# A change to a kernel

A Trainium2 kernel in raw Bass. Each change is traced through the code before it is run; then its result is given, and at the end why.

## The inputs

From the reference program:

~~~python
kernel_name = 'mk_recurrent_d1_jaxref_r8_4fe92c'
~~~

The reference program's inputs, by name, type and shape:

~~~text
L0_attn_x: float32 [8, 512, 128]
L0_attn_uv_w: float32 [128, 256]
L0_attn_o_w: float32 [128, 128]
L0_attn_rpe_pos_w: float32 [1, 32]
L0_attn_rpe_ln_w: float32 [3, 32]
L0_attn_rpe_ln_b: float32 [3, 32]
L0_attn_rpe_fc_w: float32 [3, 32, 32]
L0_attn_rpe_out_ln_w: float32 [32]
L0_attn_rpe_out_ln_b: float32 [32]
L0_attn_rpe_out_w: float32 [32, 128]
L0_ffn_W1: float32 [8, 128, 512]
L0_ffn_b1: float32 [8, 512]
L0_ffn_W2: float32 [8, 512, 128]
L0_ffn_b2: float32 [8, 128]
L0_ffn_Wr: float32 [128, 8]
L0_ffn_br: float32 [8]
L0_ffn_gamma: float32 [128]
L0_ffn_beta: float32 [128]
~~~

## The kernel

This version passes the check below. Parts that the changes do not touch are left out, as marked.

~~~python
from contextlib import ExitStack
import numpy as np
import concourse.bass as bass
from concourse import mybir
ALU = mybir.AluOpType
ACT = mybir.ActivationFunctionType
AX = mybir.AxisListType.X
F32 = mybir.dt.float32
F32R = mybir.dt.float32r
U32 = mybir.dt.uint32
P = 128
B, S, D = 8, 512, 128
E, F, TOPK = 8, 512, 2
R, L = 32, 3
NT = S // P
NC = S // 2 // P
KC = S // P
LC = S // P
FC = F // P
RG = P // R
PW = 2 * S // RG
GB = 4
HT = TOPK * FC
EPS = 1e-5
GAMMA = 0.99
LAYER_AT = [4, 7, 10, 12]
STEPS = B + 5
ROUTER_AT = B
VARIANCE_AT, ROOT_AT, LAGS_AT = 0, 2, 4
SPECTRUM_AT = [6, 7, 8, 9]
FORTH_AT = [11, 13, 15, 17, 30, 32, 34, 36]
BACK_AT = [20, 22, 24, 26, 39, 43, 47, 63]
YT_AT = [14, 18, 25, 33, 41, 49, 57]
S_AT = [23, 25, 28, 31, 42, 47, 54, 63]
TANH_AT = [20, 24, 30, 38, 45, 53, 61]
SPLIT_FROM = 5
def in_order(at):
    return [job for _, job in sorted((tile, (kind, first + n)) for (kind, first), tiles in at.items()
                                     for n, tile in enumerate(tiles))]
DVE_JOBS = in_order({
    ("w2", 0): [-1, 3, 12.5, 20.6, 29, 37, 44.9, 53],
    ("eps", L): [0.5], ("spread", L): [1], ("layer", L): [2],
    ("split", 2): [0, 0.1, 18.5, 19.2, 20.5, 22.5],
    ("products", 0): [11.1, 13, 15, 17, 30, 32, 34, 36],
    ("conv", 0): [21.6, 23.6, 25.6, 27.6, 40.9, 44.9, 48.9, 65],
    ("sum", 0): [14.5, 18, 25.5, 33.5, 41.5, 49.5, 57.5, 64.5],
    ("norm", 0): [15.6, 19.5, 26.5, 34.5, 42.3, 50.3, 58.3, 66],
    ("result", 0): [24.4, 26.7, 31, 38.5, 45.9, 56, 62.9, 70],
    ("h", HT * SPLIT_FROM): [n - 0.8 for n in range(HT * SPLIT_FROM, HT * B)]})
POOL_JOBS = in_order({
    ("w1", 0): [-2, 1.5, 8, 16, 24, 32, 40, 48],
    ("cs", 0): [-1], ("layer", L): [0.5],
    ("fold", 4): [1.6, 1.7, 19.4, 20],
    ("spectrum", 0): [11, 13, 15, 17.5, 30, 32, 34, 36.5],
    ("root", 0): [14.8, 18.2, 25.6, 33.1, 41, 49, 57, 64],
    ("affine", 0): [15.7, 19.2, 26.6, 34.6, 42, 50, 58, 65]})
STORES = [[], [], [], [0, 1], [2, 3], [4], [5], [6, 7]]
RELOADS = [[0, 1, 2, 3], [], [], [4, 5], [6, 7], [], [], []]
def shape_tables():
    k = (np.arange(S) + 0.5) * (2 * np.pi / (2 * S))
    n = S / 2 - 0.5 - np.arange(S // 2)
    cs = np.stack([np.cos(np.outer(n, k)), np.sin(np.outer(n, k))])
    fwd = cs.reshape(2, NC, P, S).transpose(2, 1, 0, 3)
    inv = cs.transpose(2, 0, 1).reshape(KC, P, 2, S // 2).transpose(1, 0, 2, 3)
    lag = np.arange(S)
    decay = GAMMA ** lag / S * np.where(lag == 0, 0.5, 1.0)
    al = np.stack([np.cos(np.outer(lag, k)), -np.sin(np.outer(lag, k))]) * decay[None, :, None]
    al = al.reshape(2, LC, P, S).transpose(2, 1, 0, 3)
    same = np.kron(np.eye(RG), np.ones((R, R)))
    sign = np.zeros((P, 4))
    for g, (even, odd) in enumerate([(0, 1), (2, 3), (0, 1), (2, 3)]):
        sign[g * R:(g + 1) * R, even] = 1
        sign[g * R:(g + 1) * R, odd] = 1 if g < 2 else -1
    c128 = np.concatenate([np.eye(P), same, sign], axis=1)
    rep = np.tile(np.eye(R), (1, RG))
    half = np.arange(PW)
    pos = np.stack([half, half + PW, -half, -half - PW])
    mask4 = np.kron(np.eye(RG), np.ones((1, R)))
    c4 = np.concatenate([pos, mask4], axis=1)
    c8 = np.concatenate([np.tile(np.arange(E), (B, 1)), np.eye(B), np.ones((B, P))], axis=1)
    f = np.float32
    c32 = np.zeros((R, P + PW + P))
    c32[:, 0:P] = rep
    c32[0:RG, P:] = c4
    wide = np.zeros((P, c128.shape[1] + c8.shape[1]))
    wide[:, 0:c128.shape[1]] = c128
    wide[0:B, c128.shape[1]:] = c8
    return {"fwd": fwd.reshape(P, -1).astype(f), "inv": inv.reshape(P, -1).astype(f),
            "lag": al.reshape(P, -1).astype(f), "c128": wide.astype(f), "c32": c32.astype(f)}
def build(nc, x, uv_w, o_w, pos_w, ln_w, ln_b, fc_w, out_ln_w, out_ln_b, out_w,
          W1, b1, W2, b2, Wr, br, gamma, beta, t_fwd, t_inv, t_lag, t_c128, t_c32, out):
    with ExitStack() as ctx:
        def sb(name, shape, dt=F32):
            return ctx.enter_context(nc.sbuf_tensor(name, shape, dt))
        def sem(name):
            return ctx.enter_context(nc.semaphore(name))
        NX = NR = 4
# ... lines 98 to 101 left out
        uT = sb("uT", [P, B, S])
        vt = sb("vt", [P, GB, 2, NC, D])
        pm = sb("pm", [P, 2, 2, NC, D])
        pm_hi = sb("pm_hi", [P, 2, NC, GB, D], F32R)
        pm_lo = sb("pm_lo", [P, 2, NC, GB, D], F32R)
        Y = sb("Y", [P, KC, 2, GB, D])
        prod = sb("prod", [P, 4, GB, D])
        A_sb = sb("A_sb", [P, KC, 2, D])
        cs_hi = sb("cs_hi", [P, NC, 2, S], F32R)
# ... lines 111 to 116 left out
        NH = 4
        h_ring = sb("h_ring", [P, NH, S])
        O_sb = sb("O_sb", [P, 2, S // 2])
        conv = sb("conv", [P, S])
        NY = 3
        yT = sb("yT", [P, NY, S])
# ... lines 123 to 159 left out
        minus_half = sb("minus_half", [P, 8])
        root = sb("root", [P, 8])
        layer_var = sb("layer_var", [P, 8])
        layer_r = sb("layer_r", [P, 8])
        def flat(t):
            return t.rearrange("p a b -> p (a b)")
# ... lines 166 to 168 left out
        uvw = O_sb[:].rearrange("p a i -> p (a i)")[:, 0:2 * D]
        b1_sb = conv[0:E, :]
        c32 = yT[:].rearrange("p a s -> p (a s)")[0:R, 0:P + PW + P]
        act, sq = flat(zb[:, 0])[:, 0:PW], flat(zb[:, 0])[:, PW:2 * PW]
# ... lines 173 to 192 left out
        bank = [ctx.enter_context(nc.psum_tensor(f"bank{n}", [P, 512], F32)) for n in range(8)]
        T_PS = bank[0:2] + bank[6:8]
        H_PS = bank[0:2]
        U_PS = OUT_PS = bank[2]
        V_PS = EO_PS = bank[3]
        R_PS = S_PS = bank[4]
        Q_PS = YT_PS = bank[5]
        RT_PS, PICK_PS = bank[0:2]
        A_PS = V_RI = bank[6:8]
# ... lines 202 to 247 left out
        def bcast(ap, shape):
            return ap.broadcast_to(list(shape))
        @block.sync
        def _(sp):
            def load_x(n):
                if n >= NX and n < B:
                    sp.wait_ge(xn_done, n - NX + 1)
                sp.dma_start(x_ring[:, n % NX], x_v[n]).then_inc(x_in[n % NX], 16)
            def reload_x(b):
                if b >= NX:
                    sp.wait_ge(out_done[b % NX], 16)
                sp.dma_start(x_ring[:, b % NX], x_v[b]).then_inc(x_in[b % NX], 16)
# ... lines 260 to 273 left out
            def fetch_w1(b):
                if b >= 1:
                    sp.wait_ge(w1_split, TOPK * b)
                for j in range(TOPK):
                    chosen[b, j] = sp.value_load(idx[b:b + 1, j:j + 1], min_val=0, max_val=E - 1)
                    sp.dma_start(w1_raw[:, j, :], W1[bass.ds(chosen[b, j], 1), :, :]
                                 .rearrange("e d f -> d (e f)")).then_inc(w1_in, 16)
            def fetch_w2(b):
                if b >= 2:
                    sp.wait_ge(w2_mm, HT * (b - 1))
                for j in range(TOPK):
                    e = sp.value_load(idx[b:b + 1, j:j + 1], min_val=0, max_val=E - 1)
                    sp.dma_start(w2_s[:, b % 2, j], w2_v[bass.ds(e, 1), :, :, :]
                                 .rearrange("e p c d -> p (e c) d")).then_inc(w2_in[b % 2], 16)
# ... lines 288 to 311 left out
        def _(act_e):
            for dst, src in ((c128[:], t_c128),):
                act_e.dma_start(dst, src).then_inc(consts_in, 16)
            for dst, src in ((c32, t_c32), (l0, pos_w.rearrange("a r -> (a r)").partition_broadcast(RG)),
                             (rows8[0:L], ln_w), (rows8[L:2 * L], ln_b),
                             (rows8[2 * L:2 * L + 1], out_ln_w.unsqueeze(0)),
                             (rows8[2 * L + 1:2 * L + 2], out_ln_b.unsqueeze(0)),
                             (fcow[:, 0:L * R].rearrange("f (l j) -> f l j", l=L),
                              fc_w.rearrange("l f j -> f l j")),
                             (fcow[:, L * R:L * R + D], out_w)):
                act_e.dma_start(dst, src).then_inc(rpe_in, 16)
            def xn_hi(b):
                act_e.wait_ge(xT_ps, b + 1)
                nc.scalar.activation(xT_hi[:, b, :], T_PS[b % NR][:], ACT.Copy,
                                     accum_out=xsum[:, b:b + 1]).then_inc(xhi_done, 1)
            def xn_hi_reversed(b):
                if b >= NR:
                    act_e.wait_ge(v_ps, b - NR + 1)
                nc.scalar.activation(xR_hi[:, b % NR], T_PS[b % NR][:, S - 1:S // 2 - 1:-1],
                                     ACT.Copy).then_inc(xrev_done, 1)
            def layer_square(n):
                act_e.wait_ge(hc_ps, n + 1)
                nc.scalar.activation(sq, R_PS[:, 0:PW], ACT.Square).then_inc(sq_done, 1)
                nc.scalar.activation(hc, R_PS[:, 0:PW], ACT.Copy).then_inc(hc_done, 1)
            def layer_silu(n):
                scale, bias = (n, L + n) if n < L else (2 * L, 2 * L + 1)
                act_e.wait_ge(nrm_done, n + 1)
                nc.scalar.activation(act, nrm, ACT.Silu, bias=lnT[:, bias:bias + 1],
                                     scale=lnT[:, scale:scale + 1]).then_inc(act_done, 1)
            def router_exponentials():
                act_e.wait_ge(nmax_done, 1)
                nc.scalar.activation(ex[:], logit[:], ACT.Exp, bias=nmax,
                                     accum_out=esum).then_inc(exp_done, 1)
                act_e.wait_ge(gap_done, 1)
                nc.scalar.activation(e1, gap, ACT.Exp).then_inc(exp2_done, 1)
            def silu_uv(b):
                act_e.wait_ge(u_ps, b + 1)
                nc.scalar.activation(uT[:, b, :], U_PS[:], ACT.Silu).then_inc(u_done, 1)
                act_e.wait_ge(v_ps, b + 1)
                if b >= GB:
                    act_e.wait_ge(pm_done, b - GB + 1)
                nc.scalar.activation(vt[:, b % GB].rearrange("p r c d -> p (r c d)"), V_PS[:],
                                     ACT.Silu).then_inc(v_done, 1)
            for b in range(STEPS):
                if 4 <= b < B + 4:
                    xn_hi_reversed(b - 4)
                if b - 1 in LAYER_AT:
                    layer_square(LAYER_AT.index(b - 1))
                if b == ROUTER_AT + 1:
                    router_exponentials()
                if 5 <= b < B + 5:
                    silu_uv(b - 5)
                if 1 <= b <= B:
                    xn_hi(b - 1)
                if b - 2 in LAYER_AT:
                    layer_silu(LAYER_AT.index(b - 2))
                if b == STEPS - 3:
                    act_e.wait_ge(cs_in, 16)
                    nc.scalar.activation(cs_hi[:].rearrange("p c r k -> p (c r k)"), cs_raw,
                                         ACT.Copy).then_inc(cs_hi_done, 1)
            def lag_rows():
                act_e.wait_ge(teto_ps, 1)
                for n in range(2):
                    nc.scalar.activation(teto[:, n].rearrange("p q d -> p (q d)"),
                                         A_PS[n][:], ACT.Copy).then_inc(teto_done, 1)
            def filter_read():
                act_e.wait_ge(A_ps, 1)
                for m in range(2):
                    nc.scalar.activation(A_sb[:, 2 * m:2 * m + 2].rearrange("p a r d -> p (a r d)"),
                                         A_PS[m][:], ACT.Copy).then_inc(A_done, 1)
            def w1_upper(b):
                act_e.wait_ge(w1_in, 16 * TOPK * (b + 1))
                if b == 1:
                    act_e.wait_ge(v_ps, B)
                if b >= 2:
                    act_e.wait_ge(h_ps, HT * (b - 1))
                for j in range(TOPK):
                    nc.scalar.activation(w1_hi[:, b % 2, j], w1_raw[:, j], ACT.Copy).then_inc(w1_hi_done, 1)
            def gelu(n):
                b, j, c = n // HT, n % HT // FC, n % FC
                act_e.wait_ge(h_ps, n + 1)
                if n >= NH:
                    act_e.wait_ge(w2_mm, n - NH + 1)
                nc.scalar.activation(h_ring[:, n % NH], H_PS[n % 2][:], ACT.Gelu,
                                     bias=b1_sel[:, c, j, b:b + 1]).then_inc(h_done, 1)
                if b >= SPLIT_FROM:
                    if n == HT * SPLIT_FROM:
                        act_e.wait_ge(vim_ps, KC * B // GB)
                    nc.scalar.activation(h_hi[:, n % NH], H_PS[n % 2][:], ACT.Gelu,
                                         bias=b1_sel[:, c, j, b:b + 1]).then_inc(h_hi_done, 1)
            def experts_out(b):
                act_e.wait_ge(w2_mm, HT * (b + 1))
                if b >= NY:
                    act_e.wait_ge(y_ps, b - NY + 1)
                nc.scalar.activation(yT[:, b % NY], OUT_PS[:], ACT.Identity,
                                     bias=b2_mix[:, b:b + 1]).then_inc(yT_done, 1)
            def odd_part(b):
                act_e.wait_ge(eo_ps, b + 1)
                if b >= 2:
                    act_e.wait_ge(eo_read, b - 1)
                nc.scalar.activation(O_sb[:, b % 2], EO_PS[:, S // 2:S], ACT.Copy).then_inc(O_done, 1)
            def gate_tanh(b):
                act_e.wait_ge(zg_done, b + 1)
                if b >= 2:
                    act_e.wait_ge(res_done, b - 1)
                nc.scalar.activation(th[:, b % 2], zb[:, b % 2], ACT.Tanh, scale=0.5).then_inc(th_done, 1)
            w1_upper(0)
            act_e.wait_ge(sel_done, 1)
            layer_square(L)
            for n in range(HT * B + 2):
                if n < HT * B:
                    gelu(n)
                    if n % HT == 0 and n // HT + 1 < B:
                        w1_upper(n // HT + 1)
                if n % HT == 1 and n >= HT:
                    experts_out(n // HT - 1)
                if n - 2 == ROOT_AT:
                    layer_silu(L)
                if n - 2 == LAGS_AT:
                    lag_rows()
                if n - 2 == SPECTRUM_AT[-1]:
                    filter_read()
                if n - 2 in BACK_AT:
                    odd_part(BACK_AT.index(n - 2))
                if n in TANH_AT:
                    gate_tanh(TANH_AT.index(n))
            gate_tanh(B - 1)
        @block.gpsimd
        def _(pool):
            steps = [0]
            def step(ins):
                steps[0] += 1
                ins.then_inc(pool_step, 1)
                pool.wait_ge(pool_step, steps[0])
            def inverse_root(out_r, var, n):
                step(nc.gpsimd.tensor_scalar(root[:, 0:n], var, EPS, None, ALU.add))
                return nc.gpsimd.tensor_tensor(out_r, root[:, 0:n], minus_half[:, 0:n], ALU.pow)
            def gate_root(b):
                pool.wait_ge(ystats_done, b + 1)
                pool.wait_ge(*((rstd_done, B) if b == 0 else (yrstd_done, b)))
                inverse_root(yrstd[:], ymv[:, :, 1], NT).then_inc(yrstd_done, 1)
            def layer_root(n):
                pool.wait_ge(varT_done, n + 1)
                if n >= 1:
                    pool.wait_ge(layer_r_done, n)
                nc.gpsimd.tensor_tensor(layer_r[:], layer_var[:], minus_half[:], ALU.pow).then_inc(
                    layer_r_done, 1)
            def rows_root(b):
                pool.wait_ge(stats_done, b + 1)
                if b >= 1:
                    pool.wait_ge(rstd_done, b)
                inverse_root(rstd[:, b], mv[:, b, :, 1], NT).then_inc(rstd_done, 1)
            def fold(b):
                pool.wait_ge(v_done, b + 1)
                if b >= 2:
                    pool.wait_ge(pm_split, b - 1)
                nc.gpsimd.tensor_tensor(pm[:, b % 2, 0], vt[:, b % GB, 0], vt[:, b % GB, 1], ALU.add)
                nc.gpsimd.tensor_tensor(pm[:, b % 2, 1], vt[:, b % GB, 0], vt[:, b % GB, 1],
                                        ALU.subtract).then_inc(pm_done, 1)
            def spectrum(q):
                pool.wait_ge(vim_read, q + 1)
                if q == KC:
                    pool.wait_ge(eo_ps, GB)
                nc.gpsimd.tensor_tensor(Y[:, q % KC, 0], prod[:, 0], prod[:, 2], ALU.subtract)
                nc.gpsimd.tensor_tensor(Y[:, q % KC, 1], prod[:, 1], prod[:, 3],
                                        ALU.add).then_inc(Y_done, 1)
            def w1_lower(b):
                for j in range(TOPK):
                    pool.wait_ge(w1_hi_done, TOPK * b + j + 1)
                    nc.gpsimd.tensor_tensor(w1_lo[:, b % 2, j], w1_raw[:, j], w1_hi[:, b % 2, j],
                                            ALU.subtract).then_inc(w1_split, 1)
            def gate_affine(b):
                if b == 0:
                    pool.wait_ge(last_in, 16 * 3)
                pool.wait_ge(z_done, b + 1)
                step(nc.gpsimd.tensor_tensor(zb[:, b % 2], zb[:, b % 2],
                                             bcast(gam[:].unsqueeze(1), [P, NT, D]), ALU.mult))
                nc.gpsimd.tensor_tensor(zb[:, b % 2], zb[:, b % 2],
                                        bcast(bet[:].unsqueeze(1), [P, NT, D]),
                                        ALU.add).then_inc(zg_done, 1)
            def cs_lower():
                pool.wait_ge(cs_hi_done, 1)
                nc.gpsimd.tensor_tensor(cs_lo[:].rearrange("p c r k -> p (c r k)"), cs_raw,
                                        cs_hi[:].rearrange("p c r k -> p (c r k)"),
                                        ALU.subtract).then_inc(cs_split, 1)
            step(nc.gpsimd.memset(minus_half[:], -0.5))
            for b in range(STEPS):
                if b < B:
                    rows_root(b)
                if 6 <= b < GB + 6:
                    fold(b - 6)
                if b - 1 in LAYER_AT:
                    layer_root(LAYER_AT.index(b - 1))
            jobs = {"w1": w1_lower, "layer": layer_root, "spectrum": spectrum, "fold": fold, "root": gate_root,
                    "affine": gate_affine}
            for what, n in POOL_JOBS:
                if what == "cs":
                    cs_lower()
                else:
                    jobs[what](n)
        @block.vector
        def _(dve):
            steps = [0]
            def step(ins):
                steps[0] += 1
                ins.then_inc(dve_step, 1)
                dve.wait_ge(dve_step, steps[0])
            def row_stats(src, st, out_mv):
                for t in range(NT):
                    last = nc.vector.bn_stats(st[:, t], src[:, t])
                step(last)
                for t in range(NT):
                    last = nc.vector.bn_aggr(out_mv[:, t], st[:, t])
                return last
            def x_stats(b):
                dve.wait_ge(x_in[b % NX], 16 * (b // NX + 1))
                if b >= 1:
                    dve.wait_ge(stats_done, b)
                row_stats(x_ring[:, b % NX], stats, mv[:, b]).then_inc(stats_done, 1)
            def normalize(b):
                dve.wait_ge(rstd_done, b + 1)
                if b >= 2:
                    dve.wait_ge(xT_ps, b - 1)
                for t in range(NT):
                    last = nc.vector.tensor_scalar(xn[:, b % 2, t], x_ring[:, b % NX, t],
                                                   mv[:, b, t, 0:1], rstd[:, b, t:t + 1],
                                                   ALU.subtract, ALU.mult)
                last.then_inc(xn_done, 1)
            def normalize_again(b):
                dve.wait_ge(x_in[b % NX], 16 * (B // NX + b // NX + 1))
                for t in range(NT):
                    last = nc.vector.tensor_scalar(yb[:, b % 2, t], x_ring[:, b % NX, t],
                                                   mv[:, b, t, 0:1], rstd[:, b, t:t + 1],
                                                   ALU.subtract, ALU.mult)
                last.then_inc(xn2_done, 1)
            def w2_scale(b):
# ... lines 548 to 554 left out
                else:
                    if b == SPLIT_FROM:
                        dve.wait_ge(vim_ps, KC * B // GB)
                    for j in range(TOPK):
                        last = nc.vector.tensor_scalar(w2_hi[:, b % 2, j], w2_s[:, b % 2, j],
# ... lines 560 to 566 left out
            def h_lower(n):
                dve.wait_ge(h_hi_done, n - HT * SPLIT_FROM + 1)
                if n == HT * SPLIT_FROM:
                    dve.wait_ge(vim_ps, KC * B // GB)
                nc.vector.tensor_tensor(h_lo[:, n % NH], h_ring[:, n % NH], h_hi[:, n % NH],
                                        ALU.subtract).then_inc(h_split, 1)
            def xn_lo(b):
                dve.wait_ge(xrev_done, b + 1)
                nc.vector.tensor_tensor(xT_lo[:, b, :], T_PS[b % NR][:], xT_hi[:, b, :],
                                        ALU.subtract)
                if b >= NR:
                    dve.wait_ge(v_ps, b - NR + 1)
                nc.vector.tensor_tensor(xR_lo[:, b % NR], T_PS[b % NR][:, S - 1:S // 2 - 1:-1],
                                        xR_hi[:, b % NR], ALU.subtract).then_inc(xlo_done, 1)
            def split_fold(b):
                dve.wait_ge(pm_done, b + 1)
                if b == GB:
                    dve.wait_ge(vim_ps, KC)
                step(nc.vector.tensor_copy(pm_hi[:, :, :, b % GB, :], pm[:, b % 2]))
                nc.vector.tensor_tensor(pm_lo[:, :, :, b % GB, :], pm[:, b % 2],
                                        pm_hi[:, :, :, b % GB, :], ALU.subtract).then_inc(pm_split, 1)
            def layer_eps(n):
                dve.wait_ge(var_ps, n + 1)
                nc.vector.tensor_scalar(layer_var[:], Q_PS[:, 0:8], EPS, None, ALU.add).then_inc(varT_done, 1)
            def layer_spread(n):
                dve.wait_ge(layer_r_done, n + 1)
                nc.vector.tensor_copy(root_b.rearrange("p (q j) -> p q j", j=R),
                                      bcast(layer_r[:].unsqueeze(2), [P, 8, R])).then_inc(root_b_done, 1)
            def layer_norm(n):
                dve.wait_ge(root_ps, n + 1)
                dve.wait_ge(hc_done, n + 1)
                nc.vector.tensor_tensor(nrm, Q_PS[:, PW:2 * PW], hc, ALU.mult).then_inc(nrm_done, 1)
            def position_weights():
                dve.wait_ge(rpe_in, 16 * 8)
                dve.wait_ge(consts_in, 16)
                nc.vector.tensor_copy(rows32.rearrange("r (g j) -> r g j", g=RG),
                                      bcast(rows8.unsqueeze(1), [8, RG, R]))
                step(nc.vector.tensor_reduce(lmean[:, 0:1], l0, AX, ALU.add))
                step(nc.vector.tensor_scalar(lmean[:, 1:2], lmean[:, 0:1], -1.0 / R, None, ALU.mult))
                step(nc.vector.tensor_scalar(l0c, l0, lmean[:, 1:2], None, ALU.add))
                nc.vector.tensor_tensor(L0.rearrange("r (g j) -> r g j", g=RG),
                                        bcast(l0c.unsqueeze(1), [RG, RG, R]),
                                        mask4.rearrange("r (g j) -> r g j", g=RG), ALU.mult)
                nc.vector.tensor_scalar(same32[:], same, 1.0 / R, None, ALU.mult).then_inc(rpe_ready, 1)
            def position_matrices():
                dve.wait_ge(rpe_pe, 1)
                nc.vector.tensor_copy(lnT[:], R_PS[:, 0:8])
                fc_ps = R_PS[:, P:P + L * R].rearrange("p (l j) -> p l j", l=L)
                step(nc.vector.tensor_reduce(fmean, fc_ps, AX, ALU.add))
                step(nc.vector.tensor_scalar(fmean, fmean, -1.0 / R, None, ALU.mult))
                step(nc.vector.tensor_tensor(fcc, fc_ps, bcast(fmean.unsqueeze(2), [P, L, R]), ALU.add))
                for n in range(L):
                    nc.vector.tensor_tensor(fc_bd[:, n], bcast(fcc[:, n].unsqueeze(1), [P, RG, R]),
                                            same.rearrange("p (g j) -> p g j", g=RG), ALU.mult)
                nc.vector.tensor_tensor(ow_v, bcast(R_PS[:, P + L * R:P + L * R + D].unsqueeze(1), [P, 4, D]),
                                        bcast(sign.unsqueeze(2), [P, 4, D]), ALU.mult).then_inc(rpe_ready, 1)
            def router_mean():
                dve.wait_ge(xhi_done, B)
                nc.vector.tensor_scalar(xmean[:], xsum[:], 1.0 / S, None, ALU.mult).then_inc(xmean_done, 1)
            def router_logits():
                dve.wait_ge(logit_ps, 1)
                step(nc.vector.tensor_tensor(logit[:], RT_PS[0:B, 0:E], br8, ALU.add))
                step(nc.vector.tensor_reduce(rx[:, 0:1], logit[:], AX, ALU.max))
                nc.vector.tensor_scalar(nmax, rx[:, 0:1], -1.0, None, ALU.mult).then_inc(nmax_done, 1)
            def router_top():
                dve.wait_ge(exp_done, 1)
                step(nc.vector.reciprocal(rx[:, 3:4], esum))
                step(nc.vector.tensor_scalar(rw[:], ex[:], rx[:, 3:4], None, ALU.mult))
                step(nc.vector.max(top8[:], rw[:]))
                nc.vector.tensor_tensor(gap, top8[:, 1:2], top8[:, 0:1], ALU.subtract).then_inc(gap_done, 1)
                nc.vector.max_index(idx[:], top8[:], rw[:]).then_inc(idx_done, 1)
                dve.wait_ge(idx_done, 1)
                step(nc.vector.tensor_copy(idxf[:], idx[:]))
                for j in range(TOPK):
                    nc.vector.tensor_scalar(onehot[:, j], iota8, idxf[:, j:j + 1], None, ALU.is_equal)
            def router_mix():
                dve.wait_ge(exp2_done, 1)
                step(nc.vector.tensor_scalar(rx[:, 6:7], e1, 1.0, None, ALU.add))
                step(nc.vector.reciprocal(cw[:, 0:1], rx[:, 6:7]))
                step(nc.vector.tensor_tensor(cw[:, 1:2], e1, cw[:, 0:1], ALU.mult))
                for j in range(TOPK):
                    nc.vector.tensor_scalar(diag[:, j], ident8, cw[:, j:j + 1], None, ALU.mult)
                step(nc.vector.tensor_scalar(ex[:], onehot[:, 0], cw[:, 0:1], None, ALU.mult))
                nc.vector.scalar_tensor_tensor(out=onehot[:, 2], in0=onehot[:, 1], scalar=cw[:, 1:2],
                                               in1=ex[:], op0=ALU.mult, op1=ALU.add).then_inc(pick_done, 1)
            def router_picks():
                dve.wait_ge(pickT_ps, 1)
                nc.vector.tensor_copy(selT[:].rearrange("e q b -> e (q b)"),
                                      RT_PS[0:E, 64:64 + 3 * B]).then_inc(pickT_done, 1)
                dve.wait_ge(sel_ps, 1)
                n1 = FC * TOPK * B
                o = 64 + n1
                nc.vector.tensor_copy(b1_sel[:].rearrange("p c j b -> p (c j b)"), PICK_PS[:, 64:64 + n1])
                nc.vector.tensor_copy(b2_mix[:], PICK_PS[:, o:o + B])
                nc.vector.tensor_copy(cw_all[:].rearrange("p j b -> p (j b)"),
                                      PICK_PS[:, o + B:o + 3 * B]).then_inc(sel_done, 1)
            for b in range(STEPS):
                if b < B:
                    x_stats(b)
                if b == 1:
                    dve.wait_ge(uvw_in, 16)
                    step(nc.vector.tensor_copy(uvw_hi[:], uvw))
                    nc.vector.tensor_tensor(uvw_lo[:], uvw, uvw_hi[:], ALU.subtract).then_inc(uvw_split, 1)
                if 1 <= b <= B:
                    normalize(b - 1)
                if b - 2 in LAYER_AT:
                    layer_spread(LAYER_AT.index(b - 2))
                if b == ROUTER_AT + 1:
                    router_logits()
                if 4 <= b < B + 4:
                    xn_lo(b - 4)
                if b == LAYER_AT[0] - 1:
                    position_weights()
                if b == LAYER_AT[0]:
                    position_matrices()
                if b == ROUTER_AT:
                    router_mean()
                if b == ROUTER_AT + 1:
                    router_top()
                if b == ROUTER_AT + 2:
                    router_mix()
                    router_picks()
                if b - 2 in LAYER_AT:
                    layer_norm(LAYER_AT.index(b - 2))
                if 7 <= b < 9:
                    split_fold(b - 7)
                if b - 1 in LAYER_AT:
                    layer_eps(LAYER_AT.index(b - 1))
            def products(q):
                kc = q % KC
                a_re = bcast(A_sb[:, kc, 0].unsqueeze(1), [P, GB, D])
                a_im = bcast(A_sb[:, kc, 1].unsqueeze(1), [P, GB, D])
                v_re = V_RI[0][:].rearrange("p (b d) -> p b d", b=GB)
                v_im = V_RI[1][:].rearrange("p (b d) -> p b d", b=GB)
                if q == 0:
                    dve.wait_ge(A_done, 2)
                if q >= 1:
                    dve.wait_ge(Y_done, q)
                dve.wait_ge(vre_ps, q + 1)
                nc.vector.tensor_tensor(prod[:, 0], v_re, a_re, ALU.mult)
                nc.vector.tensor_tensor(prod[:, 1], v_re, a_im, ALU.mult).then_inc(vre_read, 1)
                dve.wait_ge(vim_ps, q + 1)
                nc.vector.tensor_tensor(prod[:, 2], v_im, a_im, ALU.mult)
                nc.vector.tensor_tensor(prod[:, 3], v_im, a_re, ALU.mult).then_inc(vim_read, 1)
            def convolved(b):
                dve.wait_ge(O_done, b + 1)
                if b >= 1:
                    dve.wait_ge(conv_done, b)
                nc.vector.tensor_tensor(conv[:, 0:S // 2], EO_PS[:, 0:S // 2], O_sb[:, b % 2], ALU.add)
                nc.vector.tensor_tensor(conv[:, S - 1:S // 2 - 1:-1], EO_PS[:, 0:S // 2], O_sb[:, b % 2],
                                        ALU.subtract).then_inc(eo_read, 1)
                dve.wait_ge(eo_read, b + 1)
                nc.vector.tensor_tensor(uT[:, b, :], uT[:, b, :], conv[:], ALU.mult).then_inc(conv_done, 1)
            def gate_sum(b):
                normalize_again(b)
                dve.wait_ge(y_ps, b + 1)
                dve.wait_ge(xn2_done, b + 1)
                nc.vector.tensor_tensor(yb[:, b % 2].rearrange("p t d -> p (t d)"), YT_PS[:],
                                        yb[:, b % 2].rearrange("p t d -> p (t d)"),
                                        ALU.add).then_inc(y_read, 1)
                dve.wait_ge(y_read, b + 1)
                if b >= 1:
                    dve.wait_ge(z_done, b)
                row_stats(yb[:, b % 2], ystats, ymv).then_inc(ystats_done, 1)
            def gate_norm(b):
                dve.wait_ge(yrstd_done, b + 1)
                for t in range(NT):
                    last = nc.vector.tensor_scalar(zb[:, b % 2, t], yb[:, b % 2, t], ymv[:, t, 0:1],
                                                   yrstd[:, t:t + 1], ALU.subtract, ALU.mult)
                last.then_inc(z_done, 1)
            def result(b):
                w = th[:, b % 2]
                dve.wait_ge(th_done, b + 1)
                step(nc.vector.scalar_tensor_tensor(out=w, in0=w, scalar=1.0, in1=zb[:, b % 2],
                                                    op0=ALU.add, op1=ALU.mult))
                dve.wait_ge(s_ps, b + 1)
                nc.vector.tensor_tensor(w, S_PS[:].rearrange("p (t d) -> p t d", t=NT), w,
                                        ALU.mult).then_inc(s_read, 1)
                dve.wait_ge(s_read, b + 1)
                nc.vector.scalar_tensor_tensor(out=x_ring[:, b % NX], in0=w, scalar=0.5,
                                               in1=x_ring[:, b % NX], op0=ALU.mult,
                                               op1=ALU.add).then_inc(res_done, 1)
            jobs = {"w2": w2_scale, "eps": layer_eps, "spread": layer_spread, "layer": layer_norm,
                    "h": h_lower, "products": products, "conv": convolved, "split": split_fold,
                    "sum": gate_sum, "norm": gate_norm, "result": result}
            for what, n in DVE_JOBS:
                jobs[what](n)
        @block.tensor
        def _(pe):
            def three(out_ps, w_hi, w_lo, m_hi, m_lo, start=True, stop=True):
                nc.tensor.matmul(out_ps, w_hi, m_hi, start=start, stop=False)
                nc.tensor.matmul(out_ps, w_hi, m_lo, start=False, stop=False)
                return nc.tensor.matmul(out_ps, w_lo, m_hi, start=False, stop=stop)
            def transpose_x(b):
                pe.wait_ge(xn_done, b + 1)
                if b == 0:
                    pe.wait_ge(consts_in, 16)
                if b >= NR:
                    pe.wait_ge(xlo_done, b - NR + 1)
                for t in range(NT):
                    last = nc.tensor.transpose(T_PS[b % NR][:, t * P:(t + 1) * P], xn[:, b % 2, t], ident)
                last.then_inc(xT_ps, 1)
            def project(b):
                pe.wait_ge(xlo_done, b + 1)
                if b == 0:
                    pe.wait_ge(uvw_split, 1)
                if b >= 1:
                    pe.wait_ge(u_done, b)
                three(U_PS[:], uvw_hi[:, 0:D], uvw_lo[:, 0:D], xT_hi[:, b], xT_lo[:, b]).then_inc(u_ps, 1)
                if b >= 1:
                    pe.wait_ge(v_done, b)
                for r in range(2):
                    for c in range(NC):
                        rows = slice(c * P, (c + 1) * P)
                        hi, lo = (xT_hi[:, b, rows], xT_lo[:, b, rows]) if r == 0 else \
                            (xR_hi[:, b % NR, rows], xR_lo[:, b % NR, rows])
                        o = (r * NC + c) * D
                        last = three(V_PS[:, o:o + D], hi, lo,
                                     uvw_hi[:, D:2 * D], uvw_lo[:, D:2 * D])
                last.then_inc(v_ps, 1)
            def layer_product(n):
                if n == 0:
                    pe.wait_ge(rpe_ready, 2)
                    nc.tensor.matmul(R_PS[:, 0:PW], L0, pos, start=True, stop=True).then_inc(hc_ps, 1)
                else:
                    pe.wait_ge(act_done, n)
                    nc.tensor.matmul(R_PS[:, 0:PW], fc_bd[:, n - 1].rearrange("p g j -> p (g j)"), act,
                                     start=True, stop=True).then_inc(hc_ps, 1)
            def layer_variance(n):
                pe.wait_ge(sq_done, n + 1)
                for cc in range(2):
                    last = nc.tensor.matmul(Q_PS[:, cc * RG:(cc + 1) * RG], sq[:, cc * P:(cc + 1) * P],
                                            same32[:, 0:P:R], start=True, stop=True)
                last.then_inc(var_ps, 1)
            def layer_root_back(n):
                pe.wait_ge(root_b_done, n + 1)
                for cc in range(2):
                    last = nc.tensor.transpose(Q_PS[:, PW + cc * P:PW + (cc + 1) * P],
                                               root_b[:, cc * P:(cc + 1) * P], ident)
                last.then_inc(root_ps, 1)
            def even_odd_lags():
                pe.wait_ge(act_done, L + 1)
                for cc in range(2):
                    last = nc.tensor.matmul(A_PS[cc][:], act[:, cc * P:(cc + 1) * P],
                                            ow_v.rearrange("p q d -> p (q d)"), start=True, stop=True)
                last.then_inc(teto_ps, 1)
            def filter_spectrum(kc):
                if kc == 0:
                    pe.wait_ge(teto_done, 2)
                    pe.wait_ge(lag_in, 16)
                for ri in range(2):
                    o = (kc % 2) * 2 * D + ri * D
                    for lc in range(LC):
                        last = nc.tensor.matmul(A_PS[kc // 2][:, o:o + D],
                                                lag_sb[:, lc, ri, kc * P:(kc + 1) * P],
                                                teto[:, lc % 2, 2 * (lc // 2) + ri],
                                                start=(lc == 0), stop=(lc == LC - 1))
                if kc == KC - 1:
                    last.then_inc(A_ps, 1)
            def router_logits():
                pe.wait_ge(xmean_done, 1)
                pe.wait_ge(late_in, 16 * 4)
                pe.wait_ge(xlo_done, B - NR + 1)
                nc.tensor.matmul(RT_PS[0:B, 0:E], xmean[:], wr_sb[:], start=True, stop=True).then_inc(logit_ps, 1)
            def router_picks():
                pe.wait_ge(pick_done, 1)
                pe.wait_ge(xlo_done, B - NR + 2)
                for q in range(3):
                    last = nc.tensor.transpose(RT_PS[0:E, 64 + q * B:64 + (q + 1) * B], onehot[:, q], ident8)
                last.then_inc(pickT_ps, 1)
                pe.wait_ge(pickT_done, 1)
                picks = selT[:, 0:TOPK].rearrange("e j b -> e (j b)")
                w = TOPK * B
                for c in range(FC):
                    nc.tensor.matmul(PICK_PS[:, 64 + c * w:64 + (c + 1) * w], b1_sb[:, c * P:(c + 1) * P], picks,
                                     start=True, stop=True)
                o = 64 + FC * w
                nc.tensor.matmul(PICK_PS[:, o:o + B], b2_sb[:], selT[:, 2], start=True, stop=True)
                nc.tensor.matmul(PICK_PS[:, o + B:o + B + w], ones8, diag[:].rearrange("b j c -> b (j c)"),
                                 start=True, stop=True).then_inc(sel_ps, 1)
            for b in range(STEPS):
                if b == LAYER_AT[0]:
                    pe.wait_ge(rpe_ready, 1)
                    nc.tensor.transpose(R_PS[:, 0:8], rows32, ident[0:8, 0:8])
                    nc.tensor.matmul(R_PS[:, P:P + L * R + D], rep, fcow, start=True,
                                     stop=True).then_inc(rpe_pe, 1)
                if 5 <= b < B + 5:
                    project(b - 5)
                if b - 2 in LAYER_AT:
                    layer_root_back(LAYER_AT.index(b - 2))
                if b - 1 in LAYER_AT:
                    layer_variance(LAYER_AT.index(b - 1))
                if 1 <= b <= B:
                    transpose_x(b - 1)
                if b == ROUTER_AT:
                    router_logits()
                if b == ROUTER_AT + 2:
                    router_picks()
                if b in LAYER_AT:
                    layer_product(LAYER_AT.index(b))
            def hidden(n):
                b, j, c = n // HT, n % HT // FC, n % FC
                if n % FC == 0:
                    pe.wait_ge(w1_split, n // FC + 1)
                if n >= 2:
                    pe.wait_ge(h_done, n - 1)
                if n - 2 >= HT * SPLIT_FROM:
                    pe.wait_ge(h_hi_done, n - 1 - HT * SPLIT_FROM)
                col = slice(c * P, (c + 1) * P)
                three(H_PS[n % 2][:], w1_hi[:, b % 2, j, col], w1_lo[:, b % 2, j, col],
                      xT_hi[:, b], xT_lo[:, b]).then_inc(h_ps, 1)
            def expert_out(n):
                b, i = n // HT, n % HT
                if i == 0:
                    pe.wait_ge(w2_scaled, b + 1)
                    if b >= 1:
                        pe.wait_ge(yT_done, b)
                pe.wait_ge(h_done, n + 1)
                j, c = i // FC, i % FC
                if b < SPLIT_FROM:
                    nc.tensor.matmul(OUT_PS[:], w2_s[:, b % 2, j, c], h_ring[:, n % NH],
                                     start=(i == 0), stop=(i == HT - 1)).then_inc(w2_mm, 1)
                else:
                    pe.wait_ge(h_split, n - HT * SPLIT_FROM + 1)
                    three(OUT_PS[:], w2_hi[:, b % 2, j, c], w2_lo[:, b % 2, j, c],
                          h_hi[:, n % NH], h_lo[:, n % NH],
                          start=(i == 0), stop=(i == HT - 1)).then_inc(w2_mm, 1)
            def transform(q):
                kc = q % KC
# ... lines 896 to 898 left out
                if kc == 0:
                    pe.wait_ge(pm_split, GB * (q // KC + 1))
                for ri, (done, read) in enumerate(((vre_ps, vre_read), (vim_ps, vim_read))):
                    if q >= 1:
# ... lines 903 to 907 left out
                                     pm_lo[:, ri, c].rearrange("p b d -> p (b d)"),
                                     start=(c == 0), stop=(c == NC - 1))
                    last.then_inc(done, 1)
            def transform_back(b):
                pe.wait_ge(Y_done, KC * (b // GB + 1))
                if b == 0:
                    pe.wait_ge(inv_in, 16)
                if b >= 1:
                    pe.wait_ge(eo_read, b)
                for ri in range(2):
                    for kc in range(KC):
                        last = nc.tensor.matmul(EO_PS[:, ri * S // 2:(ri + 1) * S // 2],
                                                Y[:, kc, ri, b % GB], inv_sb[:, kc, ri],
                                                start=(kc == 0), stop=(kc == KC - 1))
                last.then_inc(eo_ps, 1)
            def transpose_y(b):
                pe.wait_ge(yT_done, b + 1)
                if b >= 1:
                    pe.wait_ge(y_read, b)
                for t in range(NT):
                    last = nc.tensor.transpose(YT_PS[:, t * P:(t + 1) * P],
                                               yT[:, b % NY, t * P:(t + 1) * P], ident)
                last.then_inc(y_ps, 1)
            def mixed(b):
                pe.wait_ge(conv_done, b + 1)
                if b == 0:
                    pe.wait_ge(last_in, 16 * 3)
                if b >= 1:
                    pe.wait_ge(s_read, b)
                for t in range(NT):
                    last = nc.tensor.matmul(S_PS[:, t * P:(t + 1) * P], uT[:, b, t * P:(t + 1) * P],
                                            ow_sb[:], start=True, stop=True)
                last.then_inc(s_ps, 1)
            pe.wait_ge(sel_done, 1)
            pe.wait_ge(v_done, B)
            hidden(0)
            hidden(1)
            for n in range(HT * B):
                if n + 2 < HT * B:
                    hidden(n + 2)
                expert_out(n)
                if n == VARIANCE_AT:
                    layer_variance(L)
                if n == ROOT_AT:
                    layer_root_back(L)
                if n == LAGS_AT:
                    even_odd_lags()
                if n in SPECTRUM_AT:
                    filter_spectrum(SPECTRUM_AT.index(n))
                if n in FORTH_AT:
                    transform(FORTH_AT.index(n))
                if n in BACK_AT:
                    transform_back(BACK_AT.index(n))
                if n in YT_AT:
                    transpose_y(YT_AT.index(n))
                if n in S_AT and n < HT * B - 1:
                    mixed(S_AT.index(n))
            transpose_y(B - 1)
            mixed(B - 1)
NAMES = ["L0_attn_x", "L0_attn_uv_w", "L0_attn_o_w", "L0_attn_rpe_pos_w", "L0_attn_rpe_ln_w",
         "L0_attn_rpe_ln_b", "L0_attn_rpe_fc_w", "L0_attn_rpe_out_ln_w", "L0_attn_rpe_out_ln_b",
         "L0_attn_rpe_out_w", "L0_ffn_W1", "L0_ffn_b1", "L0_ffn_W2", "L0_ffn_b2", "L0_ffn_Wr",
         "L0_ffn_br", "L0_ffn_gamma", "L0_ffn_beta"]
def kernel(**inputs):
    import concourse.bacc as bacc
    from concourse.bass_utils import run_bass_kernel_spmd
    nc = bacc.Bacc("TRN2", target_bir_lowering=False, num_devices=1)
    arrays = {f"in_{n}": np.ascontiguousarray(inputs[n]) for n in NAMES}
    arrays.update({f"table_{n}": a for n, a in shape_tables().items()})
    args = [nc.dram_tensor(n, a.shape, mybir.dt.from_np(a.dtype), kind="ExternalInput").ap()
            for n, a in arrays.items()]
    args.append(nc.dram_tensor("out_0_dram", (B, S, D), F32, kind="ExternalOutput").ap())
    build(nc, *args)
    r = run_bass_kernel_spmd(nc, [arrays], core_ids=[0])
    return r.results[0]["out_0_dram"]
~~~

## The check

Each version is built for the chip and then run in the instruction-level simulator with its race detector on. The run must end, and the outputs must be finite and agree with the reference within bounds. A version can fail by a data race, a semaphore race, a deadlock, NaN or inf, wrong values, a read of memory that it has not written, or a refusal by the build. The simulator fills memory that was never written with NaN and refuses most reads of bytes that still belong to an earlier tile.

## Change 1, to the kernel above

~~~diff
--- before.py
+++ after.py
@@ -23,37 +23,39 @@
 HT = TOPK * FC
 EPS = 1e-5
 GAMMA = 0.99
-LAYER_AT = [4, 7, 10, 12]
-STEPS = B + 5
+PROJECT_LAG = 6
+STEPS = B + PROJECT_LAG
+LOWER_AT = [4, 5, 6, 7, 8, 8, 9, 9]
+LAYER_AT = [3, 7, 11]
 ROUTER_AT = B
-VARIANCE_AT, ROOT_AT, LAGS_AT = 0, 2, 4
-SPECTRUM_AT = [6, 7, 8, 9]
-FORTH_AT = [11, 13, 15, 17, 30, 32, 34, 36]
-BACK_AT = [20, 22, 24, 26, 39, 43, 47, 63]
-YT_AT = [14, 18, 25, 33, 41, 49, 57]
-S_AT = [23, 25, 28, 31, 42, 47, 54, 63]
-TANH_AT = [20, 24, 30, 38, 45, 53, 61]
+PRODUCT_AT, VARIANCE_AT, ROOT_AT, LAGS_AT = 0, 2, 4, 7
+SPECTRUM_AT = [9, 10, 11, 12]
+FORTH_AT = [14, 16, 18, 20, 32, 34, 36, 38]
+BACK_AT = [23, 25, 27, 29, 41, 44, 48, 63]
+YT_AT = [15, 19, 26, 33, 41, 49, 57]
+S_AT = [25, 28, 30, 32, 44, 47, 52, 63]
+TANH_AT = [21, 24, 31, 38, 46, 54, 62]
 SPLIT_FROM = 5
 def in_order(at):
     return [job for _, job in sorted((tile, (kind, first + n)) for (kind, first), tiles in at.items()
                                      for n, tile in enumerate(tiles))]
 DVE_JOBS = in_order({
-    ("w2", 0): [-1, 3, 12.5, 20.6, 29, 37, 44.9, 53],
-    ("eps", L): [0.5], ("spread", L): [1], ("layer", L): [2],
-    ("split", 2): [0, 0.1, 18.5, 19.2, 20.5, 22.5],
-    ("products", 0): [11.1, 13, 15, 17, 30, 32, 34, 36],
-    ("conv", 0): [21.6, 23.6, 25.6, 27.6, 40.9, 44.9, 48.9, 65],
-    ("sum", 0): [14.5, 18, 25.5, 33.5, 41.5, 49.5, 57.5, 64.5],
-    ("norm", 0): [15.6, 19.5, 26.5, 34.5, 42.3, 50.3, 58.3, 66],
-    ("result", 0): [24.4, 26.7, 31, 38.5, 45.9, 56, 62.9, 70],
+    ("w2", 0): [-1, 3, 12.5, 20.6, 29.2, 37, 44.9, 53],
+    ("eps", L): [3], ("spread", L): [3.1], ("layer", L): [4.5],
+    ("split", 2): [0, 0.1, 21.2, 21.6, 22, 22.2],
+    ("products", 0): [14.1, 16, 18, 20, 32, 34, 36, 38.1],
+    ("conv", 0): [24.6, 26.6, 28.6, 30.6, 42.9, 45.9, 49.9, 65],
+    ("sum", 0): [15.5, 19.5, 26.3, 33.5, 41.5, 49.5, 57.5, 64.5],
+    ("norm", 0): [16.7, 20.9, 27.8, 35, 43.3, 50.9, 58.9, 66],
+    ("result", 0): [26.7, 29.5, 32.4, 39.7, 47.5, 56, 62.9, 70],
     ("h", HT * SPLIT_FROM): [n - 0.8 for n in range(HT * SPLIT_FROM, HT * B)]})
 POOL_JOBS = in_order({
     ("w1", 0): [-2, 1.5, 8, 16, 24, 32, 40, 48],
-    ("cs", 0): [-1], ("layer", L): [0.5],
-    ("fold", 4): [1.6, 1.7, 19.4, 20],
-    ("spectrum", 0): [11, 13, 15, 17.5, 30, 32, 34, 36.5],
-    ("root", 0): [14.8, 18.2, 25.6, 33.1, 41, 49, 57, 64],
-    ("affine", 0): [15.7, 19.2, 26.6, 34.6, 42, 50, 58, 65]})
+    ("cs", 0): [3.2], ("layer", L): [3],
+    ("fold", 4): [9, 10, 21.3, 21.7],
+    ("spectrum", 0): [14, 16, 18, 20, 32, 34, 36, 38.1],
+    ("root", 0): [15.8, 19.8, 26.6, 33.9, 41.9, 49.9, 57.9, 64.9],
+    ("affine", 0): [16.9, 21, 28, 35.5, 43.5, 51, 59, 66.5]})
 STORES = [[], [], [], [0, 1], [2, 3], [4], [5], [6, 7]]
 RELOADS = [[0, 1, 2, 3], [], [], [4, 5], [6, 7], [], [], []]
 def shape_tables():
@@ -353,19 +355,19 @@
                 nc.scalar.activation(vt[:, b % GB].rearrange("p r c d -> p (r c d)"), V_PS[:],
                                      ACT.Silu).then_inc(v_done, 1)
             for b in range(STEPS):
-                if 4 <= b < B + 4:
-                    xn_hi_reversed(b - 4)
+                if b - 3 in LAYER_AT:
+                    layer_silu(LAYER_AT.index(b - 3))
+                for n in (n for n in range(B) if LOWER_AT[n] == b):
+                    xn_hi_reversed(n)
                 if b - 1 in LAYER_AT:
                     layer_square(LAYER_AT.index(b - 1))
                 if b == ROUTER_AT + 1:
                     router_exponentials()
-                if 5 <= b < B + 5:
-                    silu_uv(b - 5)
+                if PROJECT_LAG <= b:
+                    silu_uv(b - PROJECT_LAG)
                 if 1 <= b <= B:
                     xn_hi(b - 1)
-                if b - 2 in LAYER_AT:
-                    layer_silu(LAYER_AT.index(b - 2))
-                if b == STEPS - 3:
+                if b == STEPS - 1:
                     act_e.wait_ge(cs_in, 16)
                     nc.scalar.activation(cs_hi[:].rearrange("p c r k -> p (c r k)"), cs_raw,
                                          ACT.Copy).then_inc(cs_hi_done, 1)
@@ -417,7 +419,7 @@
                 nc.scalar.activation(th[:, b % 2], zb[:, b % 2], ACT.Tanh, scale=0.5).then_inc(th_done, 1)
             w1_upper(0)
             act_e.wait_ge(sel_done, 1)
-            layer_square(L)
+            layer_silu(L - 1)
             for n in range(HT * B + 2):
                 if n < HT * B:
                     gelu(n)
@@ -425,6 +427,8 @@
                         w1_upper(n // HT + 1)
                 if n % HT == 1 and n >= HT:
                     experts_out(n // HT - 1)
+                if n - 2 == PRODUCT_AT:
+                    layer_square(L)
                 if n - 2 == ROOT_AT:
                     layer_silu(L)
                 if n - 2 == LAGS_AT:
@@ -498,8 +502,8 @@
             for b in range(STEPS):
                 if b < B:
                     rows_root(b)
-                if 6 <= b < GB + 6:
-                    fold(b - 6)
+                if PROJECT_LAG + 1 <= b < PROJECT_LAG + 1 + GB:
+                    fold(b - PROJECT_LAG - 1)
                 if b - 1 in LAYER_AT:
                     layer_root(LAYER_AT.index(b - 1))
             jobs = {"w1": w1_lower, "layer": layer_root, "spectrum": spectrum, "fold": fold, "root": gate_root,
@@ -673,8 +677,8 @@
                     layer_spread(LAYER_AT.index(b - 2))
                 if b == ROUTER_AT + 1:
                     router_logits()
-                if 4 <= b < B + 4:
-                    xn_lo(b - 4)
+                for n in (n for n in range(B) if LOWER_AT[n] == b):
+                    xn_lo(n)
                 if b == LAYER_AT[0] - 1:
                     position_weights()
                 if b == LAYER_AT[0]:
@@ -688,8 +692,8 @@
                     router_picks()
                 if b - 2 in LAYER_AT:
                     layer_norm(LAYER_AT.index(b - 2))
-                if 7 <= b < 9:
-                    split_fold(b - 7)
+                if PROJECT_LAG + 2 <= b < PROJECT_LAG + 4:
+                    split_fold(b - PROJECT_LAG - 2)
                 if b - 1 in LAYER_AT:
                     layer_eps(LAYER_AT.index(b - 1))
             def products(q):
@@ -850,8 +854,8 @@
                     nc.tensor.transpose(R_PS[:, 0:8], rows32, ident[0:8, 0:8])
                     nc.tensor.matmul(R_PS[:, P:P + L * R + D], rep, fcow, start=True,
                                      stop=True).then_inc(rpe_pe, 1)
-                if 5 <= b < B + 5:
-                    project(b - 5)
+                if PROJECT_LAG <= b:
+                    project(b - PROJECT_LAG)
                 if b - 2 in LAYER_AT:
                     layer_root_back(LAYER_AT.index(b - 2))
                 if b - 1 in LAYER_AT:
@@ -946,6 +950,8 @@
                 if n + 2 < HT * B:
                     hidden(n + 2)
                 expert_out(n)
+                if n == PRODUCT_AT:
+                    layer_product(L)
                 if n == VARIANCE_AT:
                     layer_variance(L)
                 if n == ROOT_AT:
~~~

### Trace

1. Diff hunks in order.
   - Constants: `PROJECT_LAG = 6`, so `STEPS` is 14. `LOWER_AT` is new. `LAYER_AT` has three entries, and `PRODUCT_AT` is new.
   - The PE tile lists, `DVE_JOBS` and `POOL_JOBS` are retimed.
   - ACT prologue: `layer_silu` moves to b-3, `xn_hi_reversed` follows `LOWER_AT`, `silu_uv` is delayed by one, and `cs_hi` moves to b=13.
   - ACT main: `layer_silu(L - 1)` comes before the loop, and `layer_square(L)` runs at n-2 == 0.
   - Pool: folds 0..3 run at b=7..10.
   - DVE: `xn_lo` follows `LOWER_AT`, and split folds 0 and 1 run at b=8,9.
   - PE: `project` runs from b=6, and `layer_product(L)` runs at n=0.

2. Could the `LOWER_AT` bunching lock the prologue?
   - The last pair falls at b=9. `xn_hi_reversed(7)` waits `v_ps` >= 4, which is `project(3)` at PE step 9.
   - That needs `u_done` and `v_done` >= 3, from `silu_uv(2)` at ACT step 8, already earlier on ACT. It also needs `xlo_done` >= 4, from DVE step 7.
   - PE step 8 has `router_logits`, which waits `xmean_done` and `xlo_done` >= 5. DVE step 8 issues `xn_lo(4)` and `xn_lo(5)`, whose `v_ps` >= 2 comes from PE step 7.
   - Nothing circular appears. Bank 0 is overwritten by the router only after `pe.wait_ge(xlo_done, B - NR + 1)`, and bank 1 only after one more.

3. Layers in the prologue.
   - Products run at PE 3, 7, 11, variance at 4, 8, 12 and root back at 5, 9, 13. DVE norm runs at 5, 9, 13.
   - ACT silu runs at 6 and 10, with the third after the loop.
   - `layer_product(1)` at 7 waits `act_done` >= 1 from ACT step 6, and product 2 at 11 waits for ACT step 10.
   - `layer_square(n)` overwrites `hc` after `layer_silu(n-1)` has waited for `nrm_done`, so the DVE read of `hc` has finished.

4. Layer 3 in the main loop.
   - PE n=0 waits `act_done` >= 3, supplied by `layer_silu(L - 1)` ahead of `gelu(0)`. Its `nrm_done` >= 3 comes from DVE step 13.
   - ACT at n=2 squares, PE n=2 takes the variance, and DVE runs eps at 3. The tie with `w2` at 3 sorts "eps" first.
   - Pool root is at 3, DVE spread at 3.1, PE root back at n=4 and DVE norm at 4.5. ACT silu is at n=6 and PE lags at n=7.
   - Each stage waits on the previous one's semaphore. `zb[:, 0]` is next written by `gate_norm(0)` at 16.7. That follows `products(0)` on DVE, whose `A_done` wait descends from the lags matmul that read `act`.

5. Folds.
   - `fold(2)` at Pool 9 needs `pm_split` >= 1 (DVE 8), and `fold(3)` at 10 needs 2 (DVE 9).
   - `silu_uv(7)` at ACT 13 needs `pm_done` >= 4, from Pool 10.
   - In the main loop, splits 2 and 3 come at 0 and 0.1 and folds 4 and 5 at 9 and 10. Split 4 at 21.2 waits `vim_ps` >= 4 (PE 20), and fold 6 at 21.3 waits `pm_split` >= 5.
   - PE 32 waits `pm_split` >= 8, reached at 22.2. These counts close.

6. Cosine split.
   - `cs_hi` is now at ACT step 13 and `cs_lower` at Pool 3.2, ahead of the first transform at PE 14.
   - The start of `transform`, the place of `cs_raw` and the sync schedule are left out, so nothing is rested on them.

7. Does `w2_scale(5)` at DVE 37 block, with the last products now at 38.1?
   - The printed part waits `vim_ps` >= 8, produced by transform 7 at PE 38.
   - The seven earlier reads it depends on end with `products(6)` at DVE 36. PE needs `w2_scaled` >= 6 only at `expert_out(40)`. No cycle forms.

8. `mixed(b)` waits `pe.wait_ge(conv_done, b + 1)` and, for b >= 1, `pe.wait_ge(s_read, b)`. `s_read` is incremented once by each `result`. The pairs to test are `S_AT[b]` against result b-1.
   - b=1: PE 28 against result(0) at 26.7. Result(0) needs `s_ps` 1 from PE 25.
   - b=2: PE 30 against result(1) at 29.5.
   - b=3: PE 32 against result(2) at 32.4. DVE first runs `products(4)` at 32, fed by `transform(4)`, which precedes `mixed` inside PE iteration 32. This one is free.
   - b=4: PE 44 against result(3) at 39.7.
   - b=5: PE 47 against result(4) at 47.5. DVE first runs `h_lower(48)` at 47.2, which needs `gelu(48)`. Its `hidden(48)` was issued in PE iteration 46, and its `w2_mm` >= 45 is met by `expert_out(44)`. This one is free too.
   - b=6: PE 52 against result(5) at 56. This gap is much larger.

9. Following b=6.
   - In PE iteration 52, `hidden(n + 2)` issues `hidden(54)`, then `expert_out(52)` runs, then `mixed(6)` waits `s_read` >= 6.
   - Only results 0..4 have incremented it, giving 5. Result(5) is at 56 in `DVE_JOBS`.
   - The `h` jobs sit at n - 0.8, so h(54) is at 53.2, h(55) at 54.2 and h(56) at 55.2, all before result(5).
   - `h_lower(55)` executes `dve.wait_ge(h_hi_done, n - HT * SPLIT_FROM + 1)`, a wait for 16.
   - The sixteenth increment belongs to `gelu(55)`, which first does `act_e.wait_ge(h_ps, n + 1)` with value 56.
   - `h_ps` reaches 56 only with `hidden(55)`, issued at the top of PE iteration 53. PE is held in iteration 52.
   - So PE waits for DVE, DVE for ACT, and ACT for PE.

10. Is there any other source for these counts?
   - `s_read` is incremented only in `result`, `h_hi_done` only in `gelu`, and `h_ps` only in `hidden`. Each DVE job executes in list order on one stream, so result(5) cannot overtake h(55).
   - Before the change the same pair was PE 54 and DVE 56. `hidden(56)` is issued at the top of iteration 54 ahead of `mixed(6)`, and h(56) is the last `h` job before result(5). That slack was exactly enough, and moving 54 to 52 removes it.

11. Remaining gate jobs.
   - Sum and norm alternate as 15.5/16.7, 19.5/20.9, 26.3/27.8 and so on, so `ymv` is consumed before it is rewritten.
   - `norm(2)` at 27.8 rewrites `zb[:, 0]` after result(0) at 26.7.
   - `conv(6)` at 49.9 needs ACT n=50, fed by `hidden(50)` at PE 48. No earlier stop shows in the printed lines.

12. Weighing. The three-engine cycle at tile 52 depends only on program order and semaphore counts, so it occurs on every schedule. The printed prologue and layer moves close with ordered accesses. The forecast is that the run stops with PE in `mixed(6)`, DVE in `h_lower(55)` and ACT in `gelu(55)`, before outputs 5 to 7 are formed.

Verdict before the run: it deadlocks (chance of passing: 3 in 100).

### Result

The version deadlocked.

~~~text
DeadlockException: Deadlock detected!
simulate(): machine quiescent with 24 timeline(s) still parked — deadlock:
  Core 0: DVE waits for ACT, ACT waits for PE, PE waits for DVE.
  Core 0: DVE is stuck at I-1837 (TensorTensor, kernel.py:575): h_hi_done (Sem172) is 15 and must be >= 16. ACT I-940 (Activation, kernel.py:402) would add 1, but comes 2 instructions after I-938, where ACT is stuck; 8 more instructions would add to it.
  Core 0: ACT is stuck at I-938 (EventSemaphore, just before kernel.py:397): h_ps (Sem170) is 55 and must be >= 56. PE I-2877 (Matmult, kernel.py:763) would add 1, but comes 7 instructions after I-2869, where PE is stuck; 8 more instructions would add to it.
  Core 0: PE is stuck at I-2869 (Matmult, kernel.py:942): s
~~~

## Trying a fix

Step 9 found this fault: PE is held in `mixed(6)` at tile 52, DVE at `h_hi_done` 15 of 16 in `h_lower(55)`, ACT at `h_ps` 55 of 56 before `gelu(55)`. The message is cut at PE's semaphore, which the code makes `s_read`. `S_AT[6]` must be at least 54.

~~~diff
--- before.py
+++ after.py
@@ -34,5 +34,5 @@
 BACK_AT = [23, 25, 27, 29, 41, 44, 48, 63]
 YT_AT = [15, 19, 26, 33, 41, 49, 57]
-S_AT = [25, 28, 30, 32, 44, 47, 52, 63]
+S_AT = [25, 28, 30, 32, 44, 47, 54, 63]
 TANH_AT = [21, 24, 31, 38, 46, 54, 62]
 SPLIT_FROM = 5
~~~

PE at 54 has issued `hidden(56)`, so `gelu(56)` and `h_lower(56)` can finish and result(5) at 56 can raise `s_read` to 6. `gate_tanh(5)` at ACT 54 needs only earlier jobs. Result(6) at 62.9 needs `s_ps` 7, given at PE 54, and `mixed(7)` follows the loop. No buffer or count is added. The remaining risk is a late fault that the stop hid, or one in left-out lines. Chance of passing: 88 in 100.

The patched version passed the check.

The run confirms the cure under the simulator, though the patched version was not run on a chip. Every wait and every increment stays; only the planned place of `mixed(6)` at 52 is given up, for the 54 that it had before the change. "`S_AT[6]` must be at least 54" holds while result(5) stays behind h(56), as it does at 56. Moving that job to 54 in `DVE_JOBS`, behind h(54) and ahead of h(55), is another place to mend, untested here.

## Why change 1 failed

The deciding rule is the code's own: each engine runs its instructions in order, so waits that close a ring across the streams stop every engine in it. Before the change, `mixed(6)` came two PE iterations later, after the `hidden` that feeds the last `h` job ahead of `result(5)`. A chip would hang too, since the debugging page of the Trainium skill lists unsatisfiable semaphore waits as a cause of kernel hangs (not run).

The trace in hindsight. The forecast of a deadlock was right, and steps 8 and 9 decided it. The patched version keeps the prologue, the layer and fold moves and the other retimed lists, and passes, so these closed in the simulator as the trace expected.

The tight pairs at b=3 and b=5 stay as the change set them. The failing run had already passed them, since PE got beyond `mixed(3)` in iteration 32 and `mixed(5)` in iteration 47. Step 6 rested nothing on left-out lines, but step 7 used more than the printed wait of `w2_scale`: the waits of `transform` on earlier reads and the increment of `w2_scaled` are in left-out lines. The failing run passed those points too, since PE was beyond `expert_out(40)`.

To carry over. When hand-placed job tiles are retimed, pair each PE wait with the DVE job that satisfies it, and check that no job queued before that one, such as an `h_lower`, needs, directly or through another engine, anything that PE issues only after the wait.
